# A change to a kernel

A Trainium2 kernel in raw Bass. Each change is traced through the code before it is run; then its result is given, and at the end why.

## The inputs

From the reference program:

~~~python
kernel_name = 'mk_xattn_ffn_d1_seqx_r4_0f6130'
~~~

The reference program's inputs, by name, type and shape:

~~~text
x: float32 [64, 128, 256]
ctx_768: float32 [64, 128, 192]
mask_BxS2_bk0: bool [64, 128]
L0_xattn_ln_x_g: float32 [192]
L0_xattn_ln_x_b: float32 [192]
L0_xattn_ln_l_g: float32 [256]
L0_xattn_ln_l_b: float32 [256]
L0_xattn_qn_g: float32 [64]
L0_xattn_kn_g: float32 [64]
L0_xattn_Wq: float32 [256, 256]
L0_xattn_Wkv: float32 [512, 192]
L0_xattn_Wlkv: float32 [512, 256]
L0_xattn_Wo: float32 [256, 256]
L0_xattn_bo: float32 [256]
L0_ffn_router_weight: float32 [32, 256]
L0_ffn_router_bias: float32 [32]
L0_ffn_gate_w: float32 [32, 128, 256]
L0_ffn_up_w: float32 [32, 128, 256]
L0_ffn_down_w: float32 [32, 256, 128]
L0_ffn_shared_gate_w: float32 [256, 256]
L0_ffn_shared_up_w: float32 [256, 256]
L0_ffn_shared_down_w: float32 [256, 256]
~~~

## The kernel

This version passes the check below. Parts that the changes do not touch are left out, as marked.

~~~python
import concourse.bass as bass
from concourse import mybir
from contextlib import ExitStack
P = 128
NB, D, DC = 64, 256, 192
H, DH = 4, 64
E, I, TOPK, NG = 32, 128, 4, 4
UNITS = NB // 2
T = NB * P
ROW = D + 2
TILES = (T * TOPK + E * (P - 1)) // P
SLOTS = 8
# ... lines 13 to 16 left out
LN_EPS, RMS_EPS = 1e-5, 1e-8
SCALE, ROUTE_SCALE = DH ** -0.5, 2.5
NEG = 1e30
BIG = 3e38
NOWHERE = T * TOPK + 7
class Unit:
    def __init__(self, i, par):
        self.i, self.par = i, par
        self.n = 2 * i + par
    def __add__(self, d):
        q, r = divmod(self.par + d, 2)
        return Unit(self.i + q, r)
    def exists(self):
        return not isinstance(self.n, int) or 0 <= self.n < UNITS
def ge(eng, sem, value):
    if isinstance(value, int) and value <= 0:
        return
    eng.wait_ge(sem, value)
def upto(value, cap):
    return min(value, cap) if isinstance(value, int) else value
def at(start, n):
    return slice(start, start + n) if isinstance(start, int) else bass.ds(start, n)
def steps_of_phase_a(eng, step, peeled=4):
    for s in range(4):
        step(Unit(s // 2, s % 2))
    with eng.Fori(2, (UNITS + 2 - peeled) // 2) as i:
        step(Unit(i, 0))
        step(Unit(i, 1))
    for s in range(UNITS + 2 - peeled, UNITS + 2):
        step(Unit(s // 2, s % 2))
def steps_of_phase_c(eng, step):
    for s in range(2):
        step(Unit(0, s))
    with eng.Fori(1, UNITS // 2 - 1) as i:
        step(Unit(i, 0))
# ... lines 52 to 65 stand in the diff
    ALU, ACT, AX = mybir.AluOpType, mybir.ActivationFunctionType, mybir.AxisListType.X
    lists = nc.dram_tensor("lists", [TILES * P, ROW], fp32).ap()
    expert_out = nc.dram_tensor("expert_out", [T * TOPK, D], fp32).ap()
    tile_table = nc.dram_tensor("tile_table", [NPT * P], i32).ap()
    with ExitStack() as c:
        def sb(name, shape, dt=fp32):
            return c.enter_context(nc.sbuf_tensor(name, shape, dt))
        def pb(name, shape):
            return c.enter_context(nc.psum_tensor(name, shape, fp32))
        def sem(name):
            return c.enter_context(nc.semaphore(name))
        x1 = sb("x1", [P, NB, D])
        mr = sb("mr", [P, NB, 2])
# ... lines 79 to 104 left out
        sq = part(2, 3 * D)
# ... lines 106 to 114 left out
        vv = part(4 * 2, H, DH + 1)
        wj = part(2, TOPK, E)
        assert used[0] <= E * 3 * D
        w_gu = arena[:, 0:E * 2 * D].rearrange("p (e k n) -> p e k n", e=E, k=2)
        w_dn = arena[:, E * 2 * D:E * 3 * D].rearrange("p (e n) -> p e n", e=E)
        pay = sb("pay", [P, 4, TOPK, ROW])
        mask_u8 = sb("mask_u8", [1, 2, 2, P], u8)
        mask_row = sb("mask_row", [1, 2, 2, 2, 2 * P], bf16)
        ones_row = sb("ones_row", [1, P], bf16)
        ones_sq = sb("ones_sq", [P, P], bf16)
        tri = sb("tri", [P, P], bf16)
        gl, bl = sb("gl", [P, 2]), sb("bl", [P, 2])
        gx, bx = sb("gx", [P, 2]), sb("bx", [P, 2])
        gqk = sb("gqk", [P, 3])
# ... lines 129 to 139 stand in the diff
        sc = sb("sc", [P, 2, E])
        sfc = sb("sfc", [P, 2, E])
        g8 = sb("g8", [P, 2, NG, 8])
        gs = sb("gs", [P, 2, 10])
        gr = sb("gr", [P, 2, 10])
        m8 = sb("m8", [P, 2, 8])
        gm = sb("gm", [P, 2, NG])
        t36 = sb("t36", [P, 2, 36])
# ... lines 148 to 150 left out
        wts = sb("wts", [P, 2, E])
        wsum = sb("wsum", [P, 2])
        before = sb("before", [P, 2, E], bf16)
# ... lines 154 to 157 left out
        new = sb("new", [P, 1, E])
# ... lines 159 to 163 left out
        history = sb("history", [P, UNITS, E])
        code = sb("code", [P, 2, E])
        code2 = sb("code2", [P, 2, E])
        c8 = sb("c8", [P, 2, 8])
        w4 = sb("w4", [P, 2, TOPK])
        slot = sb("slot", [P, 2, 2, TOPK], i32)
        place = sb("place", [P, 2, TOPK], i32)
# ... lines 171 to 175 left out
        hist_j = sb("hist_j", [P, UNITS * E], bf16)
# ... lines 177 to 183 left out
        made = sem("made")
# ... lines 185 to 187 left out
        hats, xhat = sem("hats"), sem("xhat")
# ... lines 189 to 192 left out
        sq_full, ss_done, scaled = sem("sq_full"), sem("ss_done"), [sem("scaled0"), sem("scaled1")]
        s_full, m_done, exp_done = sem("s_full"), sem("m_done"), sem("exp_done")
        pt_full, pt_ev = sem("pt_full"), sem("pt_ev")
        pv_full, on_done, ot_full, ot_ev = sem("pv_full"), sem("on_done"), sem("ot_full"), sem("ot_ev")
        y_full, y_done = sem("y_full"), sem("y_done")
        pay_x, lg_full, lg_exp = sem("pay_x"), sem("lg_full"), sem("lg_exp")
        ch_done, pos_full = sem("ch_done"), sem("pos_full")
        before_done = sem("before_done")
# ... lines 201 to 207 stand in the diff
        table_made = sem("table_made")
        table_out, table_in = sem("table_out"), sem("table_in")
        dB = sem("dB")
        blank = [sem("blank0"), sem("blank1")]
        blank_start = sem("blank_start")
        weights_e = sem("weights_e")
        rows = pay.rearrange("p a k n -> p (a k) n")
        xs = [rows[:, n, :] for n in range(SLOTS)]
# ... lines 216 to 232 left out
        sd_full, dC, dD, res_done = sem("sd_full"), sem("dC"), sem("dD"), sem("res_done")
        stored = [sem("stored0"), sem("stored1")]
        block = c.enter_context(nc.Block())
        def apart(eng, sem, value):
            if isinstance(value, int):
                return ge(eng, sem, value)
            value = eng.to_reg(value)
            eng.wait_ge(made, MADE)
# ... lines 241 to 247 stand in the diff
            return 16 * (t // SLOTS) if isinstance(t, int) else 16 // SLOTS * (t - n)
        def rsqrt(link, y, v, g, t):
            link(nc.vector.tensor_scalar(g.bitcast(i32), v.bitcast(i32), -0.5, float(0x5f3759df), ALU.mult, ALU.add))
            link(nc.vector.tensor_tensor(t, g, g, ALU.mult))
            link(nc.vector.tensor_tensor(t, t, v, ALU.mult))
            link(nc.vector.scalar_tensor_tensor(t, t, -10.0 / 3.0, t, ALU.add, ALU.mult))
            link(nc.vector.scalar_tensor_tensor(g, t, 5.0, g, ALU.add, ALU.mult))
            link(nc.vector.scalar_tensor_tensor(t, g, -27.0 / 1024.0, g, ALU.mult, ALU.mult))
            link(nc.vector.tensor_tensor(t, t, v, ALU.mult))
            link(nc.vector.scalar_tensor_tensor(y, t, 9.0 / 16.0, g, ALU.add, ALU.mult))
        def col(v, a, b):
            return v[a:b].rearrange("(p o) -> p o", o=1)
        def wide(v):
            return v.rearrange("(a n) -> a n", a=1).to_broadcast([P, v.shape[0]])
        er = arena[:, 0:2 * 2 * TOPK * D].rearrange("p (a j k n) -> p a j k n", a=2, j=2, k=TOPK)
        used[0] = 2 * 2 * TOPK * D
# ... lines 264 to 269 left out
        def _(sp):
            for dst, src in (
# ... lines 272 to 280 left out
                (gqk[0:DH, 1:2], col(qn_g, 0, DH)), (gqk[DH:P, 1:2], col(qn_g, 0, DH)),
                (gqk[0:DH, 2:3], col(kn_g, 0, DH)), (gqk[DH:P, 2:3], col(kn_g, 0, DH)),
# ... lines 283 to 286 left out
            ):
                sp.dma_start(dst, src).then_inc(consts, 16)
            def load(u):
                apart(sp, hats, u.n - 1)
                apart(sp, mask_ready, u.n - 1)
                sp.dma_start(x1[:, at(2 * u.n, 2), :],
                             x[at(2 * u.n, 2)].rearrange("j p n -> p j n")).then_inc(loaded[u.par], 16)
                sp.dma_start(c_in[:, u.par], ctx[at(2 * u.n, 2)].rearrange("j p n -> p j n"))\
                  .then_inc(loaded[u.par], 16)
                sp.dma_start(mask_u8[0:1, u.par], mask[0:1, at(2 * u.n, 2), :])\
                  .then_inc(loaded[u.par], 16)
            def blank_pages(at_page, n, signal):
                for m in range(0, n, FILL):
                    sp.dma_start(lists[at((at_page + m) * P, FILL * P), :].rearrange("(k p) n -> p k n", p=P),
                                 pad[:, :, :]).then_inc(signal, 16)
            def blank_unit(u):
                apart(sp, blank[u.par], BLANK_UNIT * u.i)
                blank_pages(2 * TOPK * u.n + E, 2 * TOPK, blank[u.par])
            def step(s):
                if (s + 3).exists():
                    load(s + 3)
                if s.exists():
                    blank_unit(s)
            load(Unit(0, 0))
            load(Unit(0, 1))
            sp.wait_ge(made, MADE)
            blank_pages(0, E, blank_start)
            load(Unit(1, 0))
# ... lines 315 to 320 stand in the diff
            sp.dma_start(w_dn, down).then_inc(weights_e, 16)
            sp.wait_ge(table_made, 1)
            sp.dma_start(tile_table.rearrange("(c p) -> p c", p=P), tab_pc[:, :]).then_inc(table_out, 16)
            sp.wait_ge(table_out, 16)
            sp.dma_start(tab[0:1, :], tile_table.rearrange("(a n) -> a n", a=1)).then_inc(table_in, 16)
            sp.wait_ge(table_in, 16)
            sp.wait_ge(scat[0], 16 * 8 * UNITS // 2)
            sp.wait_ge(scat[1], 16 * 8 * UNITS // 2)
            for par in range(2):
                sp.wait_ge(blank[par], BLANK_UNIT * UNITS // 2)
            def load_tile(t, n):
                if not (isinstance(t, int) and t < SLOTS):
                    apart(sp, xst_full, t - SLOTS + 1)
                    apart(sp, dest_kept, t - SLOTS + 1)
                sp.dma_start(xs[n], lists[at(t * P, P), :]).then_inc(xs_in[n], 16)
            for n in range(SLOTS):
                load_tile(n, n)
            with sp.Fori(SLOTS, TILES - SLOTS + 1, SLOTS) as t:
                for n in range(SLOTS):
                    load_tile(t + n, n)
            for n in range(SLOTS):
                sp.wait_ge(y_out[n], 16 * (TILES // SLOTS))
            sp.wait_ge(dn_full, TILES)
            er_d = expert_out.rearrange("(b p k) n -> p b k n", p=P, k=TOPK)
            out_d = out.rearrange("b p n -> p b n")
            def load_er(u):
                apart(sp, dC, u.n - 1)
                sp.dma_start(er[:, u.par], er_d[:, at(2 * u.n, 2)]).then_inc(er_in[u.par], 16)
# ... lines 349 to 352 left out
            with sp.Fori(2, UNITS // 2) as i:
# ... lines 354 to 356 left out
        def _(pool):
            pool.memset(ident[:, :], 0.0).then_inc(q3, 1)
            pool.memset(tri[:, :], 0.0).then_inc(q3, 1)
            pool.memset(ones_sq[:, :], 1.0).then_inc(made, 1)
            pool.memset(ones_row[:, :], 1.0).then_inc(made, 1)
            pool.memset(ones_e[:, :], 1.0).then_inc(made, 1)
            pool.memset(mask_row[:, :, :, :, :], 0.0).then_inc(q3, 1)
            pool.memset(vv[:, :, :, :], 1.0).then_inc(made, 1)
            pool.memset(before[:, :, :], 0.0).then_inc(made, 1)
            pool.memset(gs[:, :, :], BIG).then_inc(made, 1)
            pool.memset(t36[:, :, :], BIG).then_inc(made, 1)
# ... lines 368 to 373 stand in the diff
                      allow_small_or_imprecise_dtypes=True).then_inc(made, 1)
            pool.iota(place[:, :, :], pattern=[[P * TOPK, 2], [1, TOPK]], base=0,
                      channel_multiplier=TOPK).then_inc(made, 1)
            pool.wait_ge(q3, 3)
            pool.affine_select(out=ident[:, :], in_=ident[:, :], compare_op=ALU.not_equal, fill=1.0,
                               base=0, pattern=[[-1, P]], channel_multiplier=1).then_inc(made, 1)
            pool.affine_select(out=tri[:, :], in_=tri[:, :], compare_op=ALU.is_ge, fill=1.0,
                               base=0, pattern=[[-1, P]], channel_multiplier=1).then_inc(made, 1)
            pool.wait_ge(made, MADE)
            def mask_bias(u):
                apart(pool, loaded[u.par], 48 * (u.i + 1))
                apart(pool, s_full, 2 * (u.n - 1))
                pool.tensor_scalar(mask_row[0:1, u.par, :, 0, 0:P], mask_u8[0:1, u.par], NEG, -NEG,
# ... lines 387 to 401 stand in the diff
                link(pool.tensor_scalar(t, h, -10.0 / 3.0, None, ALU.add))
                link(pool.tensor_tensor(t, t, h, ALU.mult))
                link(pool.tensor_scalar(t, t, 5.0, None, ALU.add))
                link(pool.tensor_tensor(g, t, g, ALU.mult))
# ... lines 406 to 415 stand in the diff
            def add_bias(u):
                apart(pool, hats, u.n + 1)
                xu = x1[:, at(2 * u.n, 2), :]
                pool.tensor_tensor(xu, xu, bo_b[:, :].rearrange("p (o n) -> p o n", o=1).to_broadcast([P, 2, D]),
                                   ALU.add).then_inc(biased, 1)
            def places(u):
                apart(pool, pay_x, 2 * u.n + 2)
                apart(pool, placed, 2 * u.n)
                pool.tensor_copy(pay[:, 2 * u.par:2 * u.par + 2, :, D + 1:ROW].bitcast(i32),
                                 place[:, :, :].rearrange("p j (k o) -> p j k o", o=1)).then_inc(placed, 1)
# ... lines 426 to 432 stand in the diff
                apart(pool, blank[u.par], BLANK_UNIT * (u.i + 1))
                for j in range(2):
                    for k in range(TOPK):
                        pool.indirect_dma_start(
# ... lines 437 to 442 stand in the diff
                    add_bias(s + 2)
                if (s + -2).exists():
                    places(s + -2)
# ... lines 446 to 454 stand in the diff
            steps_of_phase_a(pool, step)
            def keep_dest(t, n):
                apart(pool, xs_in[n], arrived(t, n))
                apart(pool, y_out[n], left(t, n))
                pool.tensor_copy(dest[:, n, :], xs[n][:, D:ROW].bitcast(i32)).then_inc(dest_kept, 1)
            def scatter_tile(t, n):
                apart(pool, dest_kept, t + 1)
                apart(pool, yy_done, t + 1)
                pool.indirect_dma_start(
                    expert_out, bass.IndirectOffsetOnAxis(ap=dest[:, n, 1:2], axis=0),
                    yy[n], None, bounds_check=T * TOPK - 1, oob_is_err=False).then_inc(y_out[n], 16)
# ... lines 466 to 476 left out
        def _(pe):
            pe.wait_ge(consts, 16 * CONSTS)
            pe.wait_ge(made, MADE)
            def turn_inputs(u):
# ... lines 481 to 487 left out
                pe.wait_ge(hats, u.n + 1)
# ... lines 489 to 493 left out
            def turn_n1(u):
                pe.wait_ge(pay_x, 2 * u.n + 2)
                pe.wait_ge(e_x, upto(u.n + 3, UNITS))
                pe.wait_ge(e_k, upto(2 * u.n + 4, NB))
                ge(pe, e_n, u.n)
                for j in range(2):
                    for k in range(2):
                        m = pe.transpose(ps[0][:, k * D + j * P:k * D + (j + 1) * P],
                                         pay[:, 2 * u.par + j, 0, k * P:(k + 1) * P], ident[:, :])
# ... lines 503 to 528 left out
            def turn_k(u, j):
                bank = ps[1 - j]
                pe.wait_ge(scaled[j], u.n + 1)
# ... lines 532 to 547 left out
            def scores(u, j):
# ... lines 549 to 555 left out
                for ch in range(2):
                    for r in range(2):
                        rows = slice(r * DH, (r + 1) * DH)
# ... lines 559 to 569 left out
            def mix_values(u, j):
# ... lines 571 to 574 left out
                for g in range(H):
                    h = 2 * (g % 2) + g // 2
                    for key in range(2):
                        m = pe.matmul(psO[:, g * (DH + 1):(g + 1) * (DH + 1)],
# ... lines 579 to 587 left out
            def out_proj(u, j):
                b = 2 * u.n + j
                pe.wait_ge(ot_ev, b + 1)
                pe.wait_ge(pb_free, upto(2 * u.n + 4, NB))
# ... lines 592 to 594 left out
            def logits(u):
                pe.wait_ge(e_n, u.n + 1)
                ge(pe, ranks_read, u.n)
                pe.wait_ge(pc_free, upto(2 * u.n + 6, NB))
# ... lines 599 to 603 left out
            def positions(u):
                pe.wait_ge(ch_done, u.n + 1)
                pe.wait_ge(lg_exp, upto(u.n + 1, UNITS))
                pe.wait_ge(pc_free, upto(2 * u.n + 8, NB))
# ... lines 608 to 665 left out
            pe.wait_ge(rows_ready, UNITS)
# ... lines 667 to 684 left out
            def down_proj(t, n, e):
                pe.wait_ge(hh_done, t + 1)
                ge(pe, yy_done, t - 1)
                pe.matmul(dbank[n % 2][:, 0:D], hh[:, n % 4, :],
                          w_dn[:, at(e, 1), :].rearrange("p a n -> p (a n)"), start=True, stop=True)\
                  .then_inc(dn_full, 1)
            def expert(t):
                return pe.value_load(tab[0:1, at(t, 1)], min_val=0, max_val=E - 1)
# ... lines 693 to 700 left out
            with pe.Fori(SLOTS, TILES - 2 * SLOTS + 1, SLOTS) as t:
                pe.load(now_regs, tab[0:1, at(t - 1, SLOTS)])
# ... lines 703 to 743 left out
                if (s + 1).exists():
                    shared_turn(s + 1)
                if s.exists():
                    shared_up(s, 1)
            shared_turn(Unit(0, 0))
            steps_of_phase_c(pe, step)
        @block.scalar
        def _(act):
# ... lines 752 to 758 stand in the diff
                                       ACT.Identity, bias=nb[:, j:j + 1], scale=ra[:, j:j + 1])
                a.then_inc(xhat, 1)
                ge(act, t_c, u.n)
                for j in range(2):
                    a = act.activation(c_hat[:, j, :], c_in[:, u.par, j, :],
                                       ACT.Identity, bias=nb[:, 2 + j:3 + j], scale=ra[:, 2 + j:3 + j])
# ... lines 765 to 771 stand in the diff
            def inputs(u):
                act.wait_ge(t_x, u.n + 1)
                ge(act, pc_full, 2 * u.n)
                for k in range(2):
                    a = act.activation(lnT[:, k, :], ps[0][:, k * D:(k + 1) * D], ACT.Identity,
                                       bias=bl[:, k:k + 1], scale=gl[:, k:k + 1])
                a.then_inc(e_x, 1)
                act.wait_ge(t_c, u.n + 1)
# ... lines 780 to 782 left out
            def projected_q(u, j):
                b = 2 * u.n + j
                act.wait_ge(pa_full, b + 1)
                ge(act, ss_done, b - 1)
                act.activation(sq[:, j, 0:2 * D], ps[2][:, :], ACT.Square)
                ge(act, scaled[j], u.n)
                act.activation(raw[:, j, 0:2 * D], ps[2][:, :], ACT.Copy).then_inc(pa_free, 1)
            def projected_kv(u, j):
                b = 2 * u.n + j
                act.wait_ge(pb_full, b + 1)
                act.activation(sq[:, j, 2 * D:3 * D], ps[3][:, 0:D], ACT.Square).then_inc(sq_full, 1)
                act.activation(raw[:, j, 2 * D:3 * D], ps[3][:, 0:D], ACT.Copy)
                ge(act, pv_full, 2 * u.n - 3 + j)
                act.activation(vv[:, 4 * u.par + 2 * j, :, 0:DH],
                               ps[3][:, D:2 * D].rearrange("p (h d) -> p h d", d=DH), ACT.Copy).then_inc(pb_free, 1)
                act.wait_ge(pc_full, b + 1)
                act.activation(vv[:, 4 * u.par + 2 * j + 1, :, 0:DH],
                               ps[4][:, 0:D].rearrange("p (h d) -> p h d", d=DH), ACT.Copy).then_inc(pc_free, 1)
# ... lines 801 to 838 left out
            def step(s):
# ... lines 840 to 842 left out
                if a.exists():
                    projected_q(a, 0)
                    projected_kv(a, 0)
# ... lines 846 to 849 left out
                if a.exists():
                    projected_q(a, 1)
# ... lines 852 to 855 left out
                if a.exists():
                    projected_kv(a, 1)
# ... lines 858 to 868 left out
                if a.exists():
                    k_copy(a, 1)
                if cc.exists():
                    logit_exp(cc)
                if a.exists():
                    q_copy(a)
                if (s + 2).exists():
                    inputs(s + 2)
# ... lines 877 to 886 stand in the diff
            inputs(Unit(0, 1))
            steps_of_phase_a(act, step)
            act.wait_ge(table_in, 16)
            act.wait_ge(weights_e, 16 * 5)
            def rows_copy(t, n, e):
                act.wait_ge(xst_full, t + 1)
                ge(act, gu_full, t - 1)
                act.activation(xsT[:, n % 2, :], ps[n % 2][:, 0:D], ACT.Copy).then_inc(xst_ev, 1)
                act.activation(w_now[n % 2], w_gu[:, at(e, 1)].rearrange("p a k n -> p (a k) n"), ACT.Copy)\
# ... lines 896 to 900 left out
            def expert(t):
                return act.value_load(tab[0:1, at(t, 1)], min_val=0, max_val=E - 1)
# ... lines 903 to 908 left out
            with act.Fori(SLOTS, TILES - 2 * SLOTS + 1, SLOTS) as t:
                act.load(next_regs, tab[0:1, at(t + 2, SLOTS)])
# ... lines 911 to 928 left out
            def store(u):
                act.wait_ge(res_done, 2 * u.n + 2)
                act.dma_start(out_d[:, at(2 * u.n, 2), :], res[:, u.par]).then_inc(stored[u.par], 16)
# ... lines 932 to 942 left out
            for s in stored:
                act.wait_ge(s, 16 * UNITS // 2)
        @block.vector
        def _(dve):
            dve.wait_ge(consts, 16 * CONSTS)
            dve.wait_ge(made, MADE)
            def chain(order, per_unit, u):
                n = [0]
                def link(ins, before_plain=False):
                    n[0] += 1
                    ins.then_inc(order, 1)
                    (apart if before_plain else ge)(dve, order, per_unit * u.n + n[0])
                return link, n
            dve.tensor_tensor(gqk[:, 0:1], gqk[:, 1:2], gqk[:, 2:3], ALU.mult).then_inc(gains, 1)
            dve.wait_ge(gains, 1)
            dve.tensor_scalar(gqk[:, 0:1], gqk[:, 0:1], SCALE, None, ALU.mult).then_inc(gains, 1)
            dve.wait_ge(gains, 2)
            def parts_of(run):
                return run.exists(), (run + -3).exists()
            def input_statistics(run):
                apart(dve, loaded[run.par], 48 * (run.i + 1))
                for j in range(2):
                    dve.bn_stats(stats[:, j, :], x1[:, at(2 * run.n + j, 1), :].rearrange("p a n -> p (a n)"))
                    m = dve.bn_stats(stats[:, 2 + j, :], c_in[:, run.par, j, :])
                m.then_inc(dI, 1)
            def x1_statistics(run):
                link, n = chain(dN, N_LINKS, run)
                new, old = parts_of(run)
                if old:
                    u = run + -3
                    apart(dve, y_done, 2 * u.n + 2)
                    for j in range(2):
                        m = dve.bn_stats(stats[:, 4 + j, :], x1[:, at(2 * u.n + j, 1), :].rearrange("p a n -> p (a n)"))
                    link(m, True)
                else:
                    link(dve.bn_stats(stats[:, 4, :], c_in[:, run.par, 0, :]), True)
                if new:
                    apart(dve, dI, run.n + 1)
# ... lines 981 to 1010 stand in the diff
                ge(dve, exp_done, b - 1)
                dve.tensor_reduce(nmax[:, j, :], psS[:, :, :, :].rearrange("p r k n -> p (r k) n"), AX, ALU.max,
                                  negate=True).then_inc(m_done, 1)
            def normalise_o(u, j):
                b = 2 * u.n + j
                dve.wait_ge(pv_full, b + 1)
                ge(dve, ot_full, b)
                o = psO[:, 0:H * (DH + 1)].rearrange("p (g d) -> p g d", d=DH + 1)
                dve.reciprocal(rden[:, :], o[:, :, DH]).then_inc(dS, 1)
                dve.wait_ge(dS, b + 1)
                dve.tensor_tensor(o_n.rearrange("p (k r d) -> p r k d", k=2, r=2),
                                  o[:, :, 0:DH].rearrange("p (r k) d -> p r k d", k=2),
                                  rden[:, :].rearrange("p (r k o) -> p r k o", k=2, o=1).to_broadcast([P, 2, 2, DH]),
                                  ALU.mult).then_inc(on_done, 1)
            def residual(u, j):
                b = 2 * u.n + j
                dve.wait_ge(y_full, b + 1)
                dve.wait_ge(biased, u.n + 1)
                xb = x1[:, at(b, 1), :].rearrange("p a n -> p (a n)")
# ... lines 1030 to 1039 stand in the diff
                dve.tensor_tensor(*scaling(1), ALU.mult).then_inc(scaled[1], 1)
            def choose_groups(u):
                link, n = chain(dR, R_LINKS, u)
                dve.wait_ge(lg_exp, u.n + 1)
                link(dve.tensor_scalar(esc[:, :, :], esc[:, :, :], 1.0, None, ALU.add))
                link(dve.reciprocal(sc[:, :, :], esc[:, :, :]))
                link(dve.tensor_tensor(sfc[:, :, :], sc[:, :, :], rb_b[:, :, :].to_broadcast([P, 2, E]), ALU.add), True)
                for j in range(2):
                    for g in range(NG):
                        m = dve.max(g8[:, j, g, :], sfc[:, j, 8 * g:8 * g + 8])
                link(m)
                link(dve.tensor_tensor(gs[:, :, 0:NG], g8[:, :, :, 0], g8[:, :, :, 1], ALU.add), True)
# ... lines 1052 to 1058 left out
            def choose_experts(u):
                link, n = chain(dR, R_LINKS, u)
                n[0] = G_LINKS
                for j in range(2):
                    m = dve.tensor_tensor(t36[:, j, 0:E].rearrange("p (g e) -> p g e", g=NG),
                                          sfc[:, j, :].rearrange("p (g e) -> p g e", g=NG),
                                          gm[:, j, :].rearrange("p (g o) -> p g o", o=1).to_broadcast([P, NG, E // NG]),
                                          ALU.mult)
# ... lines 1067 to 1069 left out
                link(m, True)
                for j in range(2):
                    m = dve.match_replace(r36[:, j, :], n8[:, j, :], t36[:, j, :], -BIG)
                link(m)
                ge(dve, pos_full, u.n)
                link(dve.tensor_tensor(chosen[:, u.par], r36[:, :, 0:E], t36[:, :, 0:E], ALU.not_equal))
                dve.tensor_tensor(before[:, 1 - u.par, :], before[:, u.par, :], chosen[:, u.par, 0, :], ALU.add)\
                   .then_inc(ch_done, 1)
# ... lines 1078 to 1086 stand in the diff
                rank = ps[4][:, D + 2 * E:D + 4 * E].rearrange("p (j e) -> p j e", j=2)
                both = [P, 2, E]
                dve.tensor_tensor(later[:, :, :], rank, kept[:, :, :].to_broadcast(both), ALU.is_ge)
                dve.scalar_tensor_tensor(code[:, :, :], rank, 1.0, off[:, :, :].to_broadcast(both), ALU.add, ALU.add)
                dve.tensor_scalar(need_i[:, :], ps[4][:, D + 4 * E:D + 5 * E], float(P - 1), None, ALU.add)\
                   .then_inc(ranks_read, 1)
            def assign(u):
                link, n = chain(dR, R_LINKS, u)
# ... lines 1095 to 1102 stand in the diff
                link(dve.tensor_tensor(delta[:, :, :], off_n[:, :, :], off[:, :, :], ALU.subtract))
                dve.tensor_tensor(later[:, :, :], later[:, :, :], delta[:, :, :].to_broadcast(both), ALU.mult)
                link(dve.scalar_tensor_tensor(moved[:, :, :], new[:, :, :], 0.0, delta[:, :, :], ALU.is_gt, ALU.mult))
                dve.tensor_tensor(code[:, :, :], code[:, :, :], later[:, :, :], ALU.add)
                dve.tensor_tensor(off[:, :, :], off[:, :, :], moved[:, :, :], ALU.add)
                dve.tensor_copy(kept[:, :, :], need[:, :, :])
                link(dve.tensor_copy(history[:, at(u.n, 1), :], given[:, u.par:u.par + 1, :]))
                link(dve.tensor_tensor(code2[:, :, :], code[:, :, :], chosen[:, u.par], ALU.mult), True)
                for j in range(2):
                    m = dve.max(c8[:, j, :], code2[:, j, :])
                link(m)
                for j in range(2):
                    for k in range(TOPK):
# ... lines 1116 to 1127 stand in the diff
                run = s + 2
                if s.exists():
# ... lines 1130 to 1136 stand in the diff
                    choose_groups(r)
                if s.exists():
                    maxima(s, 1)
                if r.exists():
                    choose_experts(r)
                if a.exists():
                    square_sums(a, 1)
                if s.exists():
                    normalise_o(s, 0)
# ... lines 1146 to 1150 left out
                    residual(s, 0)
                    normalise_o(s, 1)
                if (s + 3).exists():
                    input_statistics(s + 3)
                if r.exists():
                    assign(r)
                if s.exists():
                    residual(s, 1)
# ... lines 1159 to 1165 stand in the diff
            scale_second(Unit(0, 0))
            steps_of_phase_a(dve, step, peeled=6)
            for q in range(NPT):
                m = dve.tensor_scalar(hist_j[:, :], history[:, :, :].rearrange("p u e -> p (u e)"), first[:, q:q + 1],
                                      0.0, ALU.is_le, ALU.add, accum_out=page_e[:, q:q + 1])
                m.then_inc(dB, 1)
                dve.wait_ge(dB, q + 1)
            dve.tensor_copy(page_i[:, :], page_e[:, :]).then_inc(dB, 1)
            dve.wait_ge(dB, NPT + 1)
            dve.tensor_scalar(tab_pc[:, :], page_i[:, :], E - 1, None, ALU.bitwise_and).then_inc(table_made, 1)
            def hidden(t, n):
                dve.wait_ge(sg_done, t + 1)
                ge(dve, dn_full, t - 3)
                dve.tensor_tensor(hh[:, n % 4, :], sg[:, n % 4, :], ps[2 + n % 2][:, P:2 * P], ALU.mult)\
                   .then_inc(hh_done, 1)
            dbank = [psS[:, 0].rearrange("p a n -> p (a n)"), psS[:, 1].rearrange("p a n -> p (a n)")]
            def weigh_result(t, n):
# ... lines 1183 to 1185 left out
                dve.tensor_scalar(yy[n], dbank[n % 2][:, 0:D], dest[:, n, 0:1].bitcast(fp32), None, ALU.mult)\
# ... lines 1187 to 1198 left out
            def norm_again(u):
                ge(dve, nt_full, u.n - 1)
                for j in range(2):
                    b = at(2 * u.n + j, 1)
                    m = dve.tensor_scalar(n1h[:, u.par, j, :], x1[:, b, :].rearrange("p a n -> p (a n)"),
                                          mr[:, b, 0:1].rearrange("p a n -> p (a n)"),
                                          mr[:, b, 1:2].rearrange("p a n -> p (a n)"), ALU.subtract, ALU.mult)
                m.then_inc(nh, 1)
            def shared_hidden(u, mm):
                dve.wait_ge(ssg_done, 2 * u.n + mm + 1)
                ge(dve, sd_full, 2 * (u.n - 1))
                dve.tensor_tensor(shh[:, u.par, mm, :], shs[:, u.par, mm, :], ps[2 + 2 * mm][:, 0:D], ALU.mult)\
                   .then_inc(sh_done, 1)
            def sum_rows(u):
                dve.wait_ge(er_in[u.par], 16 * (u.i + 1))
                dve.tensor_tensor(e2, er[:, u.par, :, 0:2, :], er[:, u.par, :, 2:4, :], ALU.add).then_inc(dC, 1)
                dve.wait_ge(dC, u.n + 1)
                dve.tensor_tensor(esum, e2[:, :, 0, :], e2[:, :, 1, :], ALU.add).then_inc(dD, 1)
                dve.wait_ge(dD, 2 * u.n + 1)
                ge(dve, stored[u.par], 16 * u.i)
                dve.tensor_tensor(res[:, u.par], esum, x1[:, at(2 * u.n, 2), :], ALU.add).then_inc(dD, 1)
                dve.wait_ge(dD, 2 * u.n + 2)
            def add_shared(u):
                for j in range(2):
                    dve.wait_ge(sd_full, 2 * u.n + j + 1)
                    dve.tensor_tensor(res[:, u.par, j, :], res[:, u.par, j, :], dbank[j][:, 0:D], ALU.add)\
# ... lines 1225 to 1269 left out
~~~

## The check

Each version is built for the chip and then run in the instruction-level simulator with its race detector on. The run must end, and the outputs must be finite and agree with the reference within bounds. A version can fail by a data race, a semaphore race, a deadlock, NaN or inf, wrong values, a read of memory that it has not written, or a refusal by the build. The simulator fills memory that was never written with NaN and refuses most reads of bytes that still belong to an earlier tile.

## Change 1, to the kernel above

~~~diff
--- before.py
+++ after.py
@@ -52,14 +52,13 @@
         step(Unit(i, 1))
     for s in range(UNITS - 2, UNITS + 1):
         step(Unit(s // 2, s % 2))
-RSQRT_STEPS = 8
-N_LINKS = 4 + RSQRT_STEPS
-G_LINKS, C_LINKS, R_LINKS = 8, 16, 26
-H_LINKS = 12
-K_LINKS = 1 + RSQRT_STEPS
+N_LINKS = 2
+G_LINKS, C_LINKS, R_LINKS = 8, 13, 23
+K_LINKS = 9
+V_LINKS = 13
 BLANK_UNIT = 16 * 2 * TOPK // FILL
 CONSTS = 23
-MADE = 16
+MADE = 18
 def build(nc, x, ctx, mask, ln_x_g, ln_x_b, ln_l_g, ln_l_b, qn_g, kn_g, wq, wkv, wlkv, wo, bo,
           rw, rb, gate, up, down, sgate, sup, sdown, out):
     fp32, bf16, i32, u8 = mybir.dt.float32, mybir.dt.bfloat16, mybir.dt.int32, mybir.dt.uint8
@@ -129,11 +128,11 @@
         bo_b = sb("bo_b", [P, D])
         rb_b = sb("rb_b", [P, 1, E])
         stats = sb("stats", [P, 6, 6])
-        mv = sb("mv", [P, 6, 2])
-        va, ra, nb = sb("va", [P, 6]), sb("ra", [P, 6]), sb("nb", [P, 6])
-        ss, rq = sb("ss", [P, 24]), sb("rq", [P, 24])
-        ry, rt = sb("ry", [P, 6]), sb("rt", [P, 6])
-        hy, ky = sb("hy", [P, 3, 12]), sb("ky", [P, 2, 12])
+        mv, nm = sb("mv", [P, 6, 2]), sb("nm", [P, 6])
+        var0, dev0 = sb("var0", [P, 18]), sb("dev0", [P, 18])
+        ra, nb = dev0[:, 0:6], sb("nb", [P, 6])
+        var1, dev1 = sb("var1", [P, 12]), sb("dev1", [P, 12])
+        hy, ky = sb("hy", [P, 3, 18]), sb("ky", [P, 2, 12])
         nmax = sb("nmax", [P, 2, H])
         rden = sb("rden", [P, H])
         esc = sb("esc", [P, 2, E])
@@ -201,7 +200,8 @@
         rows_ready = sem("rows_ready")
         scat = [sem("scat0"), sem("scat1")]
         dI, dK, dN, dR, dS = sem("dI"), sem("dK"), sem("dN"), sem("dR"), sem("dS")
-        q3, qH = sem("q3"), sem("qH")
+        q3, qV, weighed = sem("q3"), sem("qV"), sem("weighed")
+        var_ready = sem("var_ready")
         placed = sem("placed")
         biased = sem("biased")
         ranks_read = sem("ranks_read")
@@ -241,7 +241,7 @@
             eng.wait_ge(sem, value)
         def scaling(j):
             return (nqk[:, j, :].rearrange("p (g d) -> p g d", d=DH), raw[:, j, :].rearrange("p (g d) -> p g d", d=DH),
-                    rq[:, 12 * j:12 * j + 12].rearrange("p (g o) -> p g o", o=1).to_broadcast([P, 12, DH]))
+                    (dev1[:, :] if j else dev0[:, 6:18]).rearrange("p (g o) -> p g o", o=1).to_broadcast([P, 12, DH]))
         def arrived(t, n):
             return 16 * (t // SLOTS + 1) if isinstance(t, int) else 16 // SLOTS * (t - n) + 16
         def left(t, n):
@@ -315,6 +315,7 @@
             steps_of_phase_a(sp, step, peeled=6)
             sp.wait_ge(y_done, NB)
             sp.wait_ge(rows_ready, UNITS)
+            sp.wait_ge(weighed, UNITS)
             for k in range(2):
                 for which, w in ((0, gate), (1, up)):
                     sp.dma_start(w_gu[:, :, k, which * I:(which + 1) * I], w[:, k]).then_inc(weights_e, 16)
@@ -368,6 +369,8 @@
             pool.memset(pad[:, :, 0:D + 1], 0.0).then_inc(made, 1)
             pool.memset(pad[:, :, D + 1:ROW].bitcast(i32), NOWHERE).then_inc(made, 1)
             pool.memset(kept[:, :, :], 0.0).then_inc(made, 1)
+            pool.memset(var0[:, :], 1.0).then_inc(made, 1)
+            pool.memset(nm[:, :], 0.0).then_inc(made, 1)
             pool.memset(off[:, :, :], 0.0).then_inc(made, 1)
             pool.memset(given[:, :, :], 0.0).then_inc(made, 1)
             pool.iota(first[:, :], pattern=[[P * P, NPT]], base=0, channel_multiplier=P,
@@ -387,15 +390,18 @@
                                    ALU.mult, ALU.add)
                 pool.tensor_scalar(mask_row[0:1, u.par, :, 1, 0:P], mask_u8[0:1, u.par], NEG, -NEG,
                                    ALU.mult, ALU.add).then_inc(mask_ready, 1)
-            def head_norms(u):
-                v, g, h, t, y = ss[:, 0:12], hy[:, 0, :], hy[:, 1, :], hy[:, 2, :], rq[:, 0:12]
+            def deviations(run):
+                v, g, h, t = var0[:, :], hy[:, 0, :], hy[:, 1, :], hy[:, 2, :]
+                a, u = run + -1, run + -3
                 n = [0]
                 def link(ins):
                     n[0] += 1
-                    ins.then_inc(qH, 1)
-                    apart(pool, qH, H_LINKS * u.n + n[0])
-                apart(pool, ss_done, 2 * u.n + 1)
-                link(pool.tensor_scalar(v, v, 1.0 / DH, RMS_EPS * RMS_EPS, ALU.mult, ALU.max))
+                    ins.then_inc(qV, 1)
+                    apart(pool, qV, V_LINKS * run.n + n[0])
+                apart(pool, var_ready, run.n + 1)
+                if a.exists():
+                    apart(pool, ss_done, 2 * a.n + 1)
+                link(pool.tensor_scalar(v[:, 6:18], v[:, 6:18], 1.0 / DH, RMS_EPS * RMS_EPS, ALU.mult, ALU.max))
                 link(pool.tensor_scalar(g.bitcast(i32), v.bitcast(i32), -0.5, float(0x5f3759df), ALU.mult, ALU.add))
                 link(pool.tensor_tensor(h, g, g, ALU.mult))
                 link(pool.tensor_tensor(h, h, v, ALU.mult))
@@ -406,10 +412,15 @@
                 link(pool.tensor_tensor(h, g, g, ALU.mult))
                 link(pool.tensor_tensor(h, h, v, ALU.mult))
                 link(pool.tensor_scalar(h, h, -27.0 / 1024.0, 9.0 / 16.0, ALU.mult, ALU.add))
-                link(pool.tensor_tensor(y, h, g, ALU.mult))
-                assert n[0] == H_LINKS
+                apart(pool, hats, upto(run.n, UNITS))
+                apart(pool, pay_x, 2 * u.n)
+                apart(pool, scaled[0], upto(run.n - 1, UNITS))
+                link(pool.tensor_tensor(dev0[:, :], h, g, ALU.mult))
+                if u.exists():
+                    pool.tensor_copy(mr[:, at(2 * u.n, 2), 1:2], ra[:, 4:6].rearrange("p (j o) -> p j o", o=1))
+                link(pool.tensor_tensor(nb[:, :], nm[:, :], ra, ALU.mult))
+                assert n[0] == V_LINKS
             def scale_first(u):
-                head_norms(u)
                 apart(pool, pb_free, 2 * u.n + 1)
                 apart(pool, t_q, u.n)
                 pool.tensor_tensor(*scaling(0), ALU.mult).then_inc(scaled[0], 1)
@@ -426,7 +437,14 @@
                 apart(pool, placed, 2 * u.n + 1)
                 pool.tensor_scalar(place[:, :, :], place[:, :, :], float(2 * P * TOPK), None, ALU.add)\
                     .then_inc(placed, 1)
+            def weights(u):
+                apart(pool, dR, R_LINKS * (u.n + 1))
+                pool.tensor_tensor(pay[:, 2 * u.par:2 * u.par + 2, :, D:D + 1],
+                                   w4[:, :, :].rearrange("p j (k o) -> p j k o", o=1),
+                                   wsum[:, :].rearrange("p (j k o) -> p j k o", k=1, o=1).to_broadcast([P, 2, TOPK, 1]),
+                                   ALU.mult).then_inc(weighed, 1)
             def scatter(u):
+                apart(pool, weighed, u.n + 1)
                 apart(pool, rows_ready, u.n + 1)
                 if isinstance(u.n, int) and u.n == 0:
                     pool.wait_ge(blank_start, 16 * E // FILL)
@@ -437,6 +455,9 @@
                             lists, bass.IndirectOffsetOnAxis(ap=slot[:, u.par, j, k:k + 1], axis=0),
                             pay[:, 2 * u.par + j, k, :], None).then_inc(scat[u.par], 16)
             def step(s):
+                run = s + 2
+                if run.exists() or (s + -1).exists():
+                    deviations(run)
                 if (s + 1).exists():
                     scale_first(s + 1)
                 if (s + 2).exists():
@@ -446,9 +467,12 @@
                 if (s + 2).exists():
                     mask_bias(s + 2)
                 if (s + -2).exists():
+                    weights(s + -2)
                     scatter(s + -2)
             mask_bias(Unit(0, 0))
             mask_bias(Unit(0, 1))
+            deviations(Unit(0, 0))
+            deviations(Unit(0, 1))
             scale_first(Unit(0, 0))
             add_bias(Unit(0, 0))
             add_bias(Unit(0, 1))
@@ -752,7 +776,7 @@
             act.wait_ge(consts, 16 * CONSTS)
             act.wait_ge(made, MADE)
             def normalise(u):
-                act.wait_ge(dN, N_LINKS * (u.n + 1))
+                act.wait_ge(qV, V_LINKS * (u.n + 1))
                 ge(act, t_x, u.n)
                 for j in range(2):
                     a = act.activation(x_hat[:, j, :], x1[:, at(2 * u.n + j, 1), :].rearrange("p a n -> p (a n)"),
@@ -765,7 +789,7 @@
                 a.then_inc(hats, 1)
             def rows_to_scatter(u, j):
                 if j == 0:
-                    act.wait_ge(dN, N_LINKS * (u.n + 4))
+                    act.wait_ge(qV, V_LINKS * (u.n + 4))
                     ge(act, scat[u.par], 128 * u.i)
                 act.activation(pay[:, 2 * u.par + j, :, 0:D], x1[:, at(2 * u.n + j, 1), :].to_broadcast([P, TOPK, D]),
                                ACT.Identity, bias=nb[:, 4 + j:5 + j], scale=ra[:, 4 + j:5 + j]).then_inc(pay_x, 1)
@@ -877,10 +901,11 @@
             act.wait_ge(gains, 2)
             normalise(Unit(0, 0))
             inputs(Unit(0, 0))
+            projected_q(Unit(0, 0), 0)
+            projected_kv(Unit(0, 0), 0)
             normalise(Unit(0, 1))
-            for j in range(2):
-                projected_q(Unit(0, 0), j)
-                projected_kv(Unit(0, 0), j)
+            projected_q(Unit(0, 0), 1)
+            projected_kv(Unit(0, 0), 1)
             k_copy(Unit(0, 0), 0)
             k_copy(Unit(0, 0), 1)
             q_copy(Unit(0, 0))
@@ -981,30 +1006,26 @@
                 for j in range(0 if new else 4, 6 if old else 4):
                     m = dve.bn_aggr(mv[:, j, :], stats[:, j, :])
                 link(m)
-            def deviations(run):
-                link, n = chain(dN, N_LINKS, run)
-                n[0] = 2
+            def variances(run):
                 new, old = parts_of(run)
+                ge(dve, qV, V_LINKS * run.n)
                 if new:
-                    dve.tensor_scalar(va[:, 0:2], mv[:, 0:2, 1], 1.0 + LN_EPS, LN_EPS * LN_EPS, ALU.mult, ALU.add)
+                    dve.tensor_scalar(var0[:, 0:2], mv[:, 0:2, 1], 1.0 + LN_EPS, LN_EPS * LN_EPS, ALU.mult, ALU.add)
                 lo, hi = 2 if new else 4, 6 if old else 4
-                link(dve.tensor_scalar(va[:, lo:hi], mv[:, lo:hi, 1], LN_EPS, None, ALU.add))
-                lo = 0 if new else 4
-                ge(dve, hats, upto(run.n, UNITS))
-                ge(dve, pay_x, 2 * (run.n - 3))
-                rsqrt(link, ra[:, lo:hi], va[:, lo:hi], ry[:, lo:hi], rt[:, lo:hi])
+                dve.tensor_scalar(var0[:, lo:hi], mv[:, lo:hi, 1], LN_EPS, None, ALU.add)
                 if old:
                     u = run + -3
                     dve.tensor_copy(mr[:, at(2 * u.n, 2), 0:1], mv[:, 4:6, 0:1])
-                    dve.tensor_copy(mr[:, at(2 * u.n, 2), 1:2], ra[:, 4:6].rearrange("p (j o) -> p j o", o=1))
-                link(dve.scalar_tensor_tensor(nb[:, lo:hi], mv[:, lo:hi, 0], -1.0, ra[:, lo:hi], ALU.mult, ALU.mult))
-                assert n[0] == N_LINKS
+                dve.tensor_scalar(nm[:, 0:hi], mv[:, 0:hi, 0], -1.0, None, ALU.mult).then_inc(var_ready, 1)
             def square_sums(u, j):
                 b = 2 * u.n + j
                 dve.wait_ge(sq_full, b + 1)
-                ge(dve, scaled[j], u.n)
-                dve.tensor_reduce(ss[:, 12 * j:12 * j + 12], sq[:, j, :].rearrange("p (g d) -> p g d", d=DH), AX, ALU.add)\
-                   .then_inc(ss_done, 1)
+                if j == 0:
+                    ge(dve, qV, V_LINKS * (u.n + 1))
+                else:
+                    ge(dve, scaled[1], u.n)
+                dve.tensor_reduce(var1[:, :] if j else var0[:, 6:18], sq[:, j, :].rearrange("p (g d) -> p g d", d=DH),
+                                  AX, ALU.add).then_inc(ss_done, 1)
             def maxima(u, j):
                 b = 2 * u.n + j
                 dve.wait_ge(s_full, b + 1)
@@ -1030,10 +1051,10 @@
                 dve.tensor_tensor(xb, xb, ps[2 + j][:, 0:D], ALU.add).then_inc(y_done, 1)
             def scale_second(u):
                 link, n = chain(dK, K_LINKS, u)
-                v = ss[:, 12:24]
+                v = var1[:, :]
                 dve.wait_ge(ss_done, 2 * u.n + 2)
                 link(dve.tensor_scalar(v, v, 1.0 / DH, RMS_EPS * RMS_EPS, ALU.mult, ALU.max))
-                rsqrt(link, rq[:, 12:24], v, ky[:, 0, :], ky[:, 1, :])
+                rsqrt(link, dev1[:, :], v, ky[:, 0, :], ky[:, 1, :])
                 assert n[0] == K_LINKS
                 dve.wait_ge(pb_free, 2 * u.n + 2)
                 ge(dve, t_q, u.n)
@@ -1078,9 +1099,6 @@
                 link(dve.tensor_tensor(wts[:, :, :], chosen[:, u.par], sc[:, :, :], ALU.mult))
                 dve.tensor_tensor(before[:, 1 - u.par, :], before[:, 1 - u.par, :], chosen[:, u.par, 1, :], ALU.add)\
                    .then_inc(before_done, 1)
-                link(dve.tensor_reduce(wsum[:, :], wts[:, :, :], AX, ALU.add))
-                link(dve.tensor_scalar(wsum[:, :], wsum[:, :], 1e-20, None, ALU.add))
-                link(dve.reciprocal(wsum[:, :], wsum[:, :]))
                 assert n[0] == C_LINKS, n[0]
             def read_ranks(u):
                 dve.wait_ge(pos_full, u.n + 1)
@@ -1095,8 +1113,12 @@
                 n[0] = C_LINKS
                 both = [P, 2, E]
                 dve.wait_ge(ranks_read, u.n + 1)
+                ge(dve, weighed, u.n)
+                dve.tensor_reduce(wsum[:, :], wts[:, :, :], AX, ALU.add)
                 link(dve.tensor_scalar(need[:, 0, :], need_i[:, :], 7, 7, ALU.logical_shift_right, ALU.logical_shift_left))
+                dve.tensor_scalar(wsum[:, :], wsum[:, :], 1e-20, 1.0 / ROUTE_SCALE, ALU.add, ALU.mult)
                 link(dve.tensor_tensor(new[:, :, :], need[:, :, :], kept[:, :, :], ALU.subtract))
+                dve.reciprocal(wsum[:, :], wsum[:, :])
                 link(dve.tensor_tensor_scan(given[:, u.par, :], ones_e[:, :], new[:, 0, :],
                                             given[:, 1 - u.par, E - 1:E], ALU.mult, ALU.add))
                 link(dve.tensor_tensor(off_n[:, :, :], given[:, u.par:u.par + 1, :], need[:, :, :], ALU.subtract))
@@ -1116,12 +1138,7 @@
                         m = dve.scalar_tensor_tensor(wj[:, j, k, :], code2[:, j, :], c8[:, j, k:k + 1], wts[:, j, :],
                                                      ALU.is_equal, ALU.mult, accum_out=w4[:, j, k:k + 1])
                 link(m)
-                dve.tensor_scalar(slot[:, u.par], c8[:, :, 0:TOPK], -1.0, None, ALU.add)
-                for j in range(2):
-                    m = dve.tensor_scalar(pay[:, 2 * u.par + j, :, D:D + 1],
-                                          w4[:, j, :].rearrange("p (k o) -> p k o", o=1), wsum[:, j:j + 1], ROUTE_SCALE,
-                                          ALU.mult, ALU.mult)
-                m.then_inc(rows_ready, 1)
+                dve.tensor_scalar(slot[:, u.par], c8[:, :, 0:TOPK], -1.0, None, ALU.add).then_inc(rows_ready, 1)
                 assert n[0] == R_LINKS, n[0]
             def step(s):
                 a, r = s + 1, s + -2
@@ -1130,7 +1147,7 @@
                     maxima(s, 0)
                 if any(parts_of(run)):
                     x1_statistics(run)
-                    deviations(run)
+                    variances(run)
                 if a.exists():
                     square_sums(a, 0)
                 if r.exists():
@@ -1159,7 +1176,7 @@
             for par in range(2):
                 input_statistics(Unit(0, par))
                 x1_statistics(Unit(0, par))
-                deviations(Unit(0, par))
+                variances(Unit(0, par))
             input_statistics(Unit(1, 0))
             for j in range(2):
                 square_sums(Unit(0, 0), j)
~~~

### Trace

1. Diff in order.
- Constants: N_LINKS 2, C_LINKS 13, R_LINKS 23, K_LINKS 9, V_LINKS 13, MADE 18.
- Buffers: `va/ra/ss/rq/ry/rt` become `var0/dev0` (18 wide), `var1/dev1` (12) and `nm`; `ra` is `dev0[:, 0:6]`; `hy` is 18 wide.
- Semaphores: `qH` goes; `qV`, `weighed`, `var_ready` come.
- `scaling(j)` reads `dev0[:, 6:18]` or `dev1`.
- sp waits `weighed` before the gate/up loads.
- Pool: two memsets; `head_norms` becomes `deviations(run)`; new `weights(u)`; step and prologue reordered.
- Scalar: waits move from `dN` to `qV`; `normalise(Unit(0, 1))` comes after the first projection.
- Vector: `variances` replaces `deviations`; `square_sums` has new waits; `wsum` moves to `assign`; the `pay` weight column leaves Vector.

2. Counts. `made`: 16 plus two memsets is 18. Pool links: scale of v[6:18], magic, g*g, *v (4); four context links (8); g*g, *v, scalar (11); dev0 (12); nb (13), so the assert holds. `x1_statistics` has bn_stats and bn_aggr: 2. C: 16-3=13. `assign`: need, new, scan, off_n, delta, moved, history, code2, max, w4 is 10, giving 23. K is 1+8=9.

3. Run counts. With UNITS=32, pool steps run s=0..33 (loop 4..29, so run ≤31 inside). Deviations occur for runs 0, 1, then s=0..32 gives 2..34: 35 in all. Vector uses `any(parts_of(s + 2))`: s=32 has old=31, s=33 has neither. Also 35. The last scalar wait is 13*(31+4)=455=13*35. Met exactly.

4. Does anything read unwritten var0, nm or dev0? Run 0 writes var0[0:2] and [2:4]; [4:18] holds 1.0 from the memset. nm[0:4] is written, [4:6] is 0. So dev0 and nb are finite over all columns. Runs 33 and 34 have no new `a`; v[6:18] is scaled again and held at 1e-16 or above. At run 33 `nm[:, 0:6]` reads old mv[0:4], written long before. Finite throughout.

5. Can var0 be overwritten while pool works on it? Vector waits `qV >= 13*run`: run 0 none, run 1 13, run 15 195, run 34 442, each the end of the previous run. `square_sums(u, 0)` waits 13*(u+1), the end of run u, and pool reads it in run u+1 after `ss_done >= 2*a.n+1`. For u=0: 13, then pool run 1 waits for ss_done 1. For u=31: 416, used by run 32 at ss_done 63. The [0:6] reads follow `var_ready >= run+1`, incremented by the last of the queued Vector writes. The Trainium skill describes the VectorE queue as strict FIFO, and that increment is attached to an engine instruction behind the others. Both directions are closed.

6. dev0 and nb WAR. Before link 12 pool waits `hats >= run` (normalise run-1 done reading [0:4]), `pay_x >= 2*(run-3)` (rows_to_scatter run-4 done) and `scaled[0] >= run-1` (scale_first run-2 done). Run 2: 2, none, 1. Run 15: 15, 24, 14. Run 34: 32, 62, 32; all attainable. nb is written behind the same waits. The `mr` copy reads dev0 after link 12 is waited for.

7. Who orders `mr` column 1 for `norm_again`? The copy sits ahead of the nb link on Pool; each core works its own partitions in order, and the nb increment needs all cores. Run 34's qV=455 gates scalar's pay_x, then PE's n1 turn and logits, and so Vector. Vector writes column 0, different bytes. Ordered.

8. Prologue cycle? Pool run 1 needs ss_done 1, which needs `projected_kv(0,0)` on scalar. Under the old scalar order `normalise(0,1)` waiting qV 26 would stand before it; the new order puts the projection first. Vector: variances(0), then variances(1) waits 13, which pool run 0 supplies from var_ready 1 alone; then square_sums(0,0). Pool run 1 ends, normalise(0,1) proceeds, hats reaches 2, add_bias(1) passes. PE's prologue order is in left-out lines; scalar's `inputs(0,1)` comes after both projections, which gives no sign of a turn needed earlier.

9. Steady cycle, step s=10. Pool run 12 needs var_ready 13 (Vector step 10, needs y_done 20, already made by Vector in step 9) and ss_done 23, that is sq_full 23, scalar's `projected_kv(a=11, 0)`. Does scalar wait for qV of run 12 before that? Three lines precede it, unseen; `rows_to_scatter` and `normalise` calls are not printed. PE's call of `turn_n1(9)`, needing pay_x 20, is unseen too; `logits(9)` waits `pc_free` 24, so both projections of unit 11 come before logits. The printed lines close no loop. hats 12, pay_x 18 and scaled[0] 11 belong to earlier steps. `scale_first(11)` follows with fresh dev0[6:18].

10. Removed Vector waits on hats and pay_x: did they protect anything else? c_in reload waits hats, and scalar's hats now follow qV, var_ready, then Vector's reads. x1 rewriting waits on `biased`, which follows hats. Rows read by `rows_to_scatter` follow qV, var_ready and y_done. These chains survive.

11. wsum. In `assign`: the reduce follows the waited wts link; the `need` link is incremented behind the reduce and waited for before wsum is scaled; the `new` link is waited for before the reciprocal; pool waits 23*(u+1), after all. Value: w4 / ((sum+1e-20)*0.4), which is 2.5*w4/sum. WAR: `ge(dve, weighed, u.n)` covers wsum and w4, both rewritten after it. Shapes: [P,2,4,1] on each operand.

12. Could `weights(u)` overwrite a column that `scatter(u-2)` still reads? Scalar's pay_x(u) waited `scat[par] >= 128*i`; PE's n1 turn, logits, lg_exp and Vector's dR follow, and pool waits on dR. Closed. The scatter waits `weighed >= u+1`, so the DMA sees the landed column, and rows_ready for slot. sp's wait for 32 is met by 32 weights calls (s-2 = 0..31).

13. Cycle through `weighed`? Pool step s runs deviations, scale_first, bias, places, mask_bias, then weights(s-2). Vector's assign(s-2) wants weighed s-2, from weights(s-3) one step earlier. mask_bias(s+2) needs s_full 2s+2, from scores using scaled values already made. Nothing points forward.

14. Legality: Pool touches only SBUF; the ops are the same kinds at new widths. Vector's in-place shifts are untouched. Growth in space is a few hundred bytes at most.

15. No fault is found. The riskiest new access is pool's shared in-place work on var0, fed by two Vector writers; `ge(dve, qV, V_LINKS * (u.n + 1))` with `ss_done >= 2*a.n+1` closes it. The residual risk is a cycle through unprinted scalar or PE step lines. The forecast is a pass.

Verdict before the run: it passes the check (chance of passing: 82 in 100).

### Result

The version passed the check.

## Why change 1 passed

A near version read memory that it had not written, or went out of bounds:

~~~text
RuntimeError: Attempt to read data for sbuf tensor nm (id: 28) accessed memory that's partially uninitialized
~~~

From that version to this one:

~~~diff
--- before.py
+++ after.py
@@ -59,5 +59,5 @@
 BLANK_UNIT = 16 * 2 * TOPK // FILL
 CONSTS = 23
-MADE = 17
+MADE = 18
 def build(nc, x, ctx, mask, ln_x_g, ln_x_b, ln_l_g, ln_l_b, qn_g, kn_g, wq, wkv, wlkv, wo, bo,
           rw, rb, gate, up, down, sgate, sup, sdown, out):
@@ -371,4 +371,5 @@
             pool.memset(kept[:, :, :], 0.0).then_inc(made, 1)
             pool.memset(var0[:, :], 1.0).then_inc(made, 1)
+            pool.memset(nm[:, :], 0.0).then_inc(made, 1)
             pool.memset(off[:, :, :], 0.0).then_inc(made, 1)
             pool.memset(given[:, :, :], 0.0).then_inc(made, 1)
@@ -901,8 +902,9 @@
             normalise(Unit(0, 0))
             inputs(Unit(0, 0))
+            projected_q(Unit(0, 0), 0)
+            projected_kv(Unit(0, 0), 0)
             normalise(Unit(0, 1))
-            for j in range(2):
-                projected_q(Unit(0, 0), j)
-                projected_kv(Unit(0, 0), j)
+            projected_q(Unit(0, 0), 1)
+            projected_kv(Unit(0, 0), 1)
             k_copy(Unit(0, 0), 0)
             k_copy(Unit(0, 0), 1)
~~~

The new Pool `deviations` computes over all columns at once: `link(pool.tensor_tensor(nb[:, :], nm[:, :], ra, ALU.mult))` reads `nm[:, 0:6]`. `variances` writes only `nm[:, 0:hi]`, and `hi` is 4 until a run has an old unit (`run + -3`), first at run 3. So runs 0, 1 and 2 read columns 4 and 5 before any result reaches them. `pool.memset(nm[:, :], 0.0).then_inc(made, 1)` supplies those bytes. `MADE = 18` counts that memset, and Pool and Vector both wait for it before `deviations` reads `nm` or `variances` writes it.

The near version lacked that memset and had `MADE = 17`. Its message names `nm` as "partially uninitialized", which fits columns 0 to 3 written and 4 to 5 not. The deciding rule, that a `tensor_tensor` read of unwritten SBUF memory is refused, comes from the check and the message.

The other differing lines put `projected_q(Unit(0, 0), 0)` and `projected_kv(Unit(0, 0), 0)` ahead of `normalise(Unit(0, 1))`. In the older order, Scalar waits for `qV` 26, Pool run 1 waits for `ss_done` 1, and Vector's square sum needs `sq_full` from the projection behind Scalar's wait. That cycle is read from the code; it was not run, since the `nm` read stopped the near version first.

The trace in hindsight. The forecast was right. Step 4 decided it: columns 0 to 3 of `nm` come from run 0, and "[4:6] is 0" from the memset, which is exactly what the near version lacked. Step 8 found the prologue cycle that the reordered Scalar lines avoid. No step that the verdict rests on is false; step 14 speaks of Vector's "in-place shifts", but the shift that is printed reads `need_i` and writes `need`, so it is not in place. The counts recompute: 13 links per run, 35 runs, a last wait of 455, and 23 links in `dR`. Steps 8 and 9 leaned on left-out PE and Scalar step lines, and steps 7 and 12 on chains through partly omitted PE code. The pass settles, for the simulator, the doubt about a cycle there. It settles nothing about the chip.

To carry over. When per-part arithmetic is merged into one full-width instruction, check for each input column who writes it before the first run, including columns that only later runs fill, and recount the setup semaphore.
